# Multi-layer graph network forward pass over a dense 4096-node adjacency matrix

A Trainium2 kernel in raw Bass, and a series of changes to it. Each change is traced through the code, then its result is given.

The sync engine streams blocks of the adjacency matrix into four buffers `A`, the tensor engine forms products in PSUM, and the scalar, vector and pool engines turn them into each layer's output, all ordered by explicit semaphores. For the last layer the vector engine sorts up to 16 neighbour indices per row into `LST` and `IDX`. The pool engine then gathers rows of `table_d` into the two halves of `G`, one half per tile of 128 rows: eight gathers always, and eight spare ones in steps of two, issued only where a flag in `used` is set. The vector engine reduces each filled half by maximum into `V`, between maxima taken from PSUM into `OT`. `g_in` and `g_more` count landed gathers, `g_seen` counts spare steps dealt with, and `g_used` hands a half back to the pool engine.

## The inputs

The reference program's inputs, by name, type and shape:

~~~text
x: float32 [4096, 128]
adj: float32 [4096, 4096]
L0_gnn_W1: float32 [128, 128]
L0_gnn_f1: float32 [4096]
L0_gnn_W2: float32 [128, 128]
L0_gnn_f2: float32 [4096]
L1_gnn_ff0_w: float32 [2, 128, 128]
L1_gnn_ff1_w: float32 [2, 128, 128]
L1_gnn_attn_w: float32 [2, 256]
L1_gnn_g1: float32 [128]
L1_gnn_b1: float32 [128]
L1_gnn_g2: float32 [128]
L1_gnn_b2: float32 [128]
L2_gnn_W: float32 [128, 128]
L2_gnn_B: float32 [128]
L2_gnn_mu: float32 [1]
L2_gnn_sigma: float32 [1]
L3_gnn_weight: float32 [128, 128]
L3_gnn_bias: float32 [128]
~~~

## The kernel

This version passes the check below. Parts that the changes do not touch are left out, as marked.

~~~python
from contextlib import ExitStack
import concourse.bass as bass
from concourse import mybir
P = 128
N = 4096
NT = N // P
HALF = N // 2
BANK = 512
NBUF = 4
ITERS = HALF // BANK
SLOTS = 2
REST = 16
SPARE = 8
STEP = 2
QC = 1024
RANK = 200.0
SPREAD = 60.0
EPS = 1e-5
BIG = 3.4028234663852886e38
TINY = 1e-15
F32 = mybir.dt.float32
BF16 = mybir.dt.bfloat16
# ... lines 23 to 25 left out
ALU = mybir.AluOpType
ACT = mybir.ActivationFunctionType
AX = mybir.AxisListType
RMAX = bass.bass_isa.ReduceOp.max
# ... lines 30 to 33 left out
USES_POOL = USES_L3 + 2 * ITERS
L1_LOADS = 4 * 8
def program(nc, x, xT, adj, adjT, W1, f1, W2, f2, ff0, ff0T, ff1T, attc, g1, b1, g2, b2,
            L2W, L2B, mu, sigma, L3W, L3b, out, upto=9, spread=SPREAD, limit=0.0):
    with ExitStack() as ctx:
        def sb(name, shape, dt=F32):
            return ctx.enter_context(nc.sbuf_tensor(name, shape, dt))
        def sem(name):
            return ctx.enter_context(nc.semaphore(name))
        onehot_d = nc.dram_tensor("onehot_d", (SLOTS * NT * 2 * P, HALF // 4), F32, kind="Internal").ap()
        cand_d = nc.dram_tensor("cand_d", (P, NT * NT * 8), BF16, kind="Internal").ap()
        smax_d = nc.dram_tensor("smax_d", (2 * NT, P), F32, kind="Internal").ap()
        table_d = nc.dram_tensor("table_d", (N + P, P), F32, kind="Internal").ap()
        A = [sb(f"A{b}", [P, N]) for b in range(NBUF)]
        X = sb("X", [P, NT, P])
        V = sb("V", [P, NT, P])
        OT = sb("OT", [P, N])
        VS = sb("VS", [P, NBUF, 2, P])
# ... lines 52 to 56 left out
        RH = sb("RH", [P, 2 * P + 5])
# ... lines 58 to 64 left out
        REGION = 21184
        R = sb("R", [P, REGION])
        def region(at, words, dt=F32):
            v = R[:, at:at + words]
            return v if dt == F32 else v.bitcast(dt)
        PS = ctx.enter_context(nc.psum_tensor("PS", [P, 8 * BANK], F32))
        acc = PS[:, 0:4 * BANK]
        def bank(k, n=BANK):
            return PS[:, k * BANK:k * BANK + n]
# ... lines 74 to 151 left out
        g_more = [sem(f"g_more{w}") for w in range(2)]
        g_seen = [sem(f"g_seen{w}") for w in range(2)]
        g_used = [sem(f"g_used{w}") for w in range(2)]
        px_full = sem("px_full")
        px_free = sem("px_free")
# ... lines 157 to 163 left out
        block = ctx.enter_context(nc.Block())
        def settled(engine):
            engine.nop(nofuse=True)
        class Run:
            def __init__(self):
                self.n = 0
# ... lines 170 to 173 left out
        SB = region(8704, 2048, FP8).rearrange("p (w k n) -> p w k n", w=2, k=2)
# ... lines 175 to 178 left out
        HW = 2 * P + 5
# ... lines 180 to 183 left out
        QA = region(at, 6 * QC).rearrange("p (w k n) -> p w k n", w=3, k=2)
        QB = region(at + 6 * QC, 2 * QC).rearrange("p (k n) -> p k n", k=2)
        QT = region(at, 8 * QC).rearrange("p (k n) -> p k n", k=2)
        at += 8 * QC
        dst2 = region(at, 2 * NT).rearrange("p (t k) -> p t k", k=2)
        MX = region(at + 2 * NT, 2 * NT).rearrange("p (k t) -> p k t", k=2)
        MXT = region(at + 4 * NT, P)
        ext = region(at + 4 * NT + P, 16)
        at += 4 * NT + P + 16
        attw = region(at, 4)
        rden = region(at + 4, 16)
        assert at + 20 <= REGION
        Mt = VS[:, :, :, :].rearrange("p a b c -> p (a b c)").bitcast(BF16).rearrange("p (w n) -> p w n", w=2)
        SRv = SRt
        U = region(0, 8 * HALF).rearrange("p (w n) -> p w n", w=8)
        T = region(8 * HALF, 2 * HALF).rearrange("p (w n) -> p w n", w=2)
        BB = region(10 * HALF, P)
        DD = region(10 * HALF + P, 2 * P)
        OP = region(0, 3 * NT * P // 2, BF16).rearrange("p (e t c) -> p e t c", e=3, t=NT)
        OPw = region(0, 3 * NT * P // 2).rearrange("p (e t c) -> p e t c", e=3, t=NT)
        HOTW = HALF * SLOTS // 2
        pat = 3 * NT * P // 2
        cand2 = region(pat, 4096, BF16).rearrange("p (t n) -> p t n", t=NT)
        r1 = region(pat + 4096, 4096)
        G = region(pat + 8192, 2 * REST * P).rearrange("p (w k c) -> p w k c", w=2, k=REST)
        pat += 8192 + 2 * REST * P
        LST = region(pat, NT * REST).rearrange("p (t e) -> p t e", e=REST)
        IDX = region(pat + NT * REST, NT * REST, U32).rearrange("p (t e) -> p t e", e=REST)
        pat += 2 * NT * REST
        K1 = region(pat, 256)
        K2 = region(pat + 256, 256)
        segb = region(pat + 512, 256)
        segi = region(pat + 768, 256, I32)
        pat += 1024
        m8x = region(pat, 32)
        ixs = region(pat + 32, 2 * REST, U32).rearrange("p (w e) -> p w e", w=2)
        bad = region(pat + 64, 16)
        rowm = region(pat + 80, NT)
        assert pat + 80 + NT <= REGION
        steps = m8x.bitcast(I32)
        assert NT * REST // STEP <= 256
        lists_any, lists_all, used = K2[:, 0:NT * REST // STEP], segb[:, 0:NT * REST // STEP], segi[:, 0:NT * REST // STEP]
        e_t = region(0, 4 * BANK).rearrange("p (w n) -> p w n", w=4)
        r_t = region(4 * BANK, 4 * BANK).rearrange("p (w n) -> p w n", w=4)
        def v_of(p):
            return V[:, :, :] if p % 2 == 0 else Vb
        def swapped(p):
            return 1 if p >= 2 else 0
        def blk(h, it, b):
            return (16 * h + 8 * it + 2 * b) % NT
        NGRP = NBUF * 2 * SLOTS
        A_L1 = 2 * ITERS
        @block.sync
        def _(sp):
            sp.dma_start(xT_s[:, :], xT).then_inc(x_in, 16)
            sp.dma_start(X[:, :, :], x.rearrange("(t p) c -> p t c", p=P)).then_inc(x_in, 16)
            def load_A(u, b, j, h):
                sp.dma_start(A[b][:, :].rearrange("p (k n) -> p k n", k=2),
                             adjT[ds(j * P, 2 * P), ds(h * HALF, HALF)].rearrange("(k p) n -> p k n", p=P))\
                    .then_inc(a_in[b], 16)
            def load_V(b, j, v):
                sp.dma_start(VS[:, b, :, :], v[:, ds(j, 2), :]).then_inc(vs_in[b], 16)
            def product_loads(u0, v, swap, ready, units, aofs=0):
                for b in range(NBUF):
                    if aofs and b == 0:
                        sp.wait_ge(mask_made, L1_LOADS * 4)
                    sp.wait_ge(a_out[b], u0)
                    if units and b % 2 == 0:
                        sp.wait_ge(mk[b // 2], u0)
                    load_A(u0, b, blk(0, 0, b ^ swap), 0)
# ... lines 254 to 256 left out
                with sp.Fori(1, 2 * ITERS) as n:
                    h = sp.snap(n // ITERS)
                    first = sp.snap((n * 8 + h * 16) % NT, max_val=NT - 8)
                    for b in range(NBUF):
                        j = sp.snap(first + 2 * (b ^ swap), max_val=NT - 2)
                        sp.wait_ge(a_out[b], n + u0)
                        if units and b % 2 == 0:
# ... lines 264 to 280 left out
            def load_chunk(b, q, j0):
                sp.dma_start(A[b][:, :].rearrange("p (k n) -> p k n", k=4),
                             adjT[ds(j0 * P, 4 * P), ds(q * QC, QC)].rearrange("(k p) n -> p k n", p=P))\
                    .then_inc(a_in[b], 16)
            sp.wait_ge(flag_made, 1)
            flag = sp.value_load(ext[0:1, 12:13].bitcast(I32), min_val=0, max_val=1)
            for b in range(NBUF):
                sp.wait_ge(a_out[b], USES_L2)
            with sp.If(flag > 0):
                for k in range(2):
                    sp.dma_start(smax_d[k * NT:(k + 1) * NT, :].rearrange("t p -> p t"),
# ... lines 292 to 326 left out
            def finish(n):
                sp.wait_ge(x_ready, n)
                sp.dma_start(out.rearrange("(t p) c -> p t c", p=P), X[:, :, :]).then_inc(out_st, 16)
                sp.wait_ge(out_st, 16)
# ... lines 331 to 390 left out
        def _(pool):
            n = Run()
            def step(ins):
                n.n += 1
                ins.then_inc(consts, 1)
                pool.wait_ge(consts, n.n)
            step(pool.memset(ident[:, :], 0.0))
# ... lines 398 to 412 left out
            step(pool.memset(cols[:, 13:14], TINY))
            step(pool.iota(cols[:, 14:15].bitcast(I32), pattern=[[0, 1]], base=1, channel_multiplier=1))
            step(pool.tensor_copy(cols[:, 6:7], cols[:, 14:15].bitcast(I32)))
            pool.dma_start(Wt[:, 0, :], W1).then_inc(w_in, 16)
            pool.dma_start(Wt[:, 1, :], W2).then_inc(w_in, 16)
# ... lines 418 to 428 left out
            for p in range(4):
                with pool.Fori(0, 2 * ITERS) as n:
                    it = pool.snap(n + 2 * ITERS * p)
                    h = pool.snap(n // ITERS)
                    first = pool.snap((n * 8 + h * 16) % NT, max_val=NT - 8)
                    for w in range(2):
                        row = pool.snap(((first + 2 * ((2 * w) ^ swapped(p)) + p % 2) * 2 + h) * P, max_val=(2 * NT - 1) * P)
                        pool.wait_ge(y_act, 8 * it + (4 * w + 5))
                        pool.dma_start(onehot_d[ds(row, P), :], SBw[:, w, 0, :]).then_inc(s_st[w][0], 16)
# ... lines 438 to 451 left out
            pool.partition_all_reduce(ext[:, 4:8], ext[:, 0:4], P, RMAX).then_inc(ext_all, 1)
            with pool.Fori(0, 4) as q:
                for s in range(32):
                    pool.wait_ge(r_made, 64 * q + (2 * s + 2))
                    pool.wait_ge(mask_made, 32 * q + (s + 1))
                    pool.tensor_tensor(QA[:, s % 3, 1, :], QA[:, s % 3, 1, :], Mt[:, s % 2, :], ALU.mult)\
                        .then_inc(p_made[1], 1)
            if upto == 1:
                return
            pool.wait_ge(x_ready, 2)
            pool.tensor_copy(DD[:, 0:P], notid[:, :])
            pool.memset(DD[:, P:2 * P], 1.0).then_inc(dd_made, 1)
            with pool.Fori(0, 2 * ITERS) as n:
                for k in range(8):
                    b, jj = k // 2, k % 2
                    pool.wait_ge(u_made, 8 * n + (k + 1))
                    pool.wait_ge(n_made, 8 * n + k)
                    pool.tensor_tensor(T[:, k % 2, :], A[b][:, jj * HALF:(jj + 1) * HALF], U[:, k, :], ALU.mult)\
                        .then_inc(t_made, 1)
            if upto == 2:
                return
            for b in range(NBUF):
                pool.wait_ge(a_out[b], USES_L3)
            pool.iota(segi.rearrange("p (s e) -> p s e", e=8), pattern=[[P, NT], [0, 8]], base=0,
                      channel_multiplier=0).then_inc(seg_made, 1)
            pool.wait_ge(seg_made, 1)
            pool.tensor_copy(segb, segi).then_inc(seg_made, 1)
            pool.wait_ge(idx_made, 1)
            pool.partition_all_reduce(lists_all, lists_any, P, RMAX).then_inc(used_made, 1)
            pool.wait_ge(used_made, 1)
            pool.tensor_scalar(lists_all, lists_all, 0.0, None, ALU.is_gt).then_inc(used_made, 1)
            pool.wait_ge(used_made, 2)
            pool.tensor_copy(used, lists_all).then_inc(used_made, 1)
            pool.wait_ge(used_made, 3)
            pool.wait_ge(tab_out, 32)
            with pool.Fori(0, NT // 2) as n:
                for w in range(2):
                    pool.wait_ge(g_used[w], n)
                    pool.tensor_copy(ixs[:, w, :], IDX[:, ds(2 * n + w, 1), :].squeeze(1)).then_inc(ix_cp, 1)
                    pool.wait_ge(ix_cp, 2 * n + (w + 1))
                    settled(pool)
                    def gather(e, landed):
                        pool.indirect_dma_start(G[:, w, e, :], None, table_d,
                                                bass.IndirectOffsetOnAxis(ap=ixs[:, w, e:e + 1], axis=0))\
                            .then_inc(landed, 16)
                    for e in range(REST - SPARE):
                        gather(e, g_in[w])
                    for e in range(REST - SPARE, REST, STEP):
                        some = pool.value_load(used[0:1, ds(pool.snap((2 * n + w) * (REST // STEP) + e // STEP), 1)],
                                               min_val=0, max_val=1)
                        with pool.If(some > 0):
                            for i in range(STEP):
                                gather(e + i, g_more[w])
                            pool.sem_inc(g_seen[w], 1)
                        with pool.Else():
                            pool.memset(G[:, w, e:e + STEP, :], 0.0).then_inc(g_seen[w], 1)
            pool.wait_ge(bad_made, 1)
            pool.partition_all_reduce(bad[:, 4:5], bad[:, 0:1], P, RMAX).then_inc(bad_all, 1)
        @block.tensor
        def _(pe):
            ms = Run()
            drained = [0]
            def drain():
                pe.wait_ge(ms_free, ms.n)
                drained[0] = ms.n
            def misc(n=BANK):
                if ms.n - 3 > drained[0]:
                    pe.wait_ge(ms_free, ms.n - 3)
                k = 4 + ms.n % 4
                ms.n += 1
                return bank(k, n)
            def transposes(src):
                for g in range(8):
                    m = misc()
                    for k in range(4):
                        t = 4 * g + k
                        last = pe.transpose(m[:, k * P:(k + 1) * P], src(t), ident[:, :])
                    last.then_inc(ms_full, 1)
            def features(lhsT, rhs):
                for g in range(8):
                    m = misc()
                    for k in range(4):
                        last = pe.matmul(m[:, k * P:(k + 1) * P], lhsT(4 * g + k), rhs, start=True, stop=True)
                    last.then_inc(ms_full, 1)
# ... lines 536 to 552 left out
            UNIT_AT = {2 + 3 * s + 16 * w: (w, s) for w in range(2) for s in range(5)}
            def product(u0, aofs=0, p=None, weights=False):
                with pe.Fori(0, 2) as h:
                    pe.wait_ge(acc_free, 4 * (u0 // (2 * ITERS)) * 2 + 4 * h)
                    def one(it, first, last):
                        u = pe.snap(h * ITERS + it)
                        for b in range(NBUF):
# ... lines 560 to 562 left out
                            for m in range(8):
# ... lines 564 to 573 left out
                                if m == 7:
                                    ins.then_inc(a_out[b], 1)
                                if p is not None and 8 * b + m in UNIT_AT:
                                    unit_step(*UNIT_AT[8 * b + m], u + u0)
# ... lines 578 to 616 left out
            drain()
            def source_rows(q, k, used):
                pe.wait_ge(src_used, used)
                for e in range(2):
                    last = pe.matmul(bank(6 + e), SRv[:, k, :], OT[:, ds(q * QC + e * BANK, BANK)],
                                     start=True, stop=True)
                last.then_inc(src_full, 1)
            def region_of(k, it):
                r = 8 * k + it
                return PS[:, (r // 3) * BANK + (r % 3) * (P + 1):(r // 3) * BANK + (r % 3 + 1) * (P + 1)]
# ... lines 627 to 717 left out
        def _(act):
            ms = Run()
            def misc(n=BANK):
                ms.n += 1
                act.wait_ge(ms_full, ms.n)
                return bank(4 + (ms.n - 1) % 4, n)
            act.wait_ge(consts, 14)
            act.sem_inc(y_act, 1)
            def unit_chunk(w, s, it):
                act.wait_ge(y_done, 8 * it + (4 * w + s + 1))
                settled(act)
                if s == 0:
                    act.wait_ge(s_st[w][0], 16 * it)
                    settled(act)
                act.activation(SB[:, w, 0, s * BANK:(s + 1) * BANK], bank(4 + s % 2), ACT.Relu,
                               bias=cols[:, 7:8], saturate=False).then_inc(y_act, 1)
            def keep_cand(w, it, h, j):
                act.wait_ge(m8_done, 8 * it + (4 * w + 5))
                dst = cand.rearrange("p (h t) j e -> p h t j e", h=2)
                act.activation(dst[:, ds(h, 1), :, ds(j, 1), :], m8[:, w, :, :].unsqueeze(1), ACT.Copy)\
                    .then_inc(c_cp[w], 1)
# ... lines 739 to 756 left out
            def to_v(v, scale=None, last=True):
                for g in range(8):
# ... lines 759 to 762 left out
                    else:
                        for k in range(4):
                            t = 4 * g + k
                            ins = act.activation(v[:, t, :], m[:, k * P:(k + 1) * P], ACT.Copy,
                                                 scale=scale[:, t:t + 1])
                        ins.then_inc(ms_free, 1)
                act.wait_ge(ms_free, ms.n)
                act.sem_inc(v_ready, 1)
# ... lines 771 to 785 left out
            def std(n, slot=0):
                act.wait_ge(ln_var, n)
                act.activation(rstd[:, slot, :], rstd[:, slot, :], ACT.Sqrt).then_inc(ln_std, 1)
            def turned(dst, scale, bias):
                for g in range(8):
                    m = misc()
                    act.activation(dst[:, g * BANK:(g + 1) * BANK], m, ACT.Identity, scale=scale, bias=bias)\
                        .then_inc(ms_free, 1)
                act.wait_ge(ms_free, ms.n)
# ... lines 795 to 808 left out
            with act.Fori(0, 4) as q:
                for s in range(32):
                    j = act.snap((8 * q + s) % NT, max_val=NT - 1)
                    if s != 2:
                        act.wait_ge(p_used, 64 * q + (2 + 2 * s if s < 2 else 2 * s))
                    for k in range(2):
                        if s == 0:
# ... lines 816 to 821 left out
                        act.activation(QB[:, k, :], Bx[:, k, 1, :], ACT.Exp,
                                       bias=dst2[:, ds(j, 1), k:k + 1].squeeze(1)).then_inc(q_made, 1)
            for k in range(2):
                std(3 + k, k)
# ... lines 826 to 842 left out
            def guess(k, n, step):
                b, jj = k // 2, k % 2
                if step == 0:
                    act.wait_ge(s_made, 8 * n + (k + 1))
                    act.wait_ge(a_out[b], n + USES_L2)
                    act.activation(U[:, k, :], A[b][:, jj * HALF:(jj + 1) * HALF], ACT.Ln, bias=cols[:, 13:14])\
                        .then_inc(lnr, 1)
                else:
                    act.wait_ge(lnr, 8 * n + (k + 1))
                    act.activation(U[:, k, :], U[:, k, :], ACT.Exp, scale=-1.0).then_inc(u_made, 1)
            def weight(k, n, step):
                if step == 0:
                    act.wait_ge(n_made, 8 * n + (k + 2))
                    act.activation(U[:, k, :], U[:, k, :], ACT.Square, scale=cols[:, 11:12], bias=cols[:, 12:13])\
                        .then_inc(sq_made, 1)
                else:
                    act.wait_ge(sq_made, 8 * n + (k + 1))
                    act.activation(U[:, k, :], U[:, k, :], ACT.Exp, scale=-1.0).then_inc(e_made, 1)
            def guesses(first, n):
                for step in range(2):
                    for k in range(first, first + 4):
                        guess(k, n, step)
            def weights(first, n):
                for k in range(first, first + 4):
                    for step in range(2):
                        weight(k, n, step)
# ... lines 869 to 903 left out
        def _(dve):
            own = Run()
            ms = Run()
            lns = Run()
            def did(ins):
                own.n += 1
                ins.then_inc(dv, 1)
                return own.n
            def after(n):
                dve.wait_ge(dv, n)
# ... lines 914 to 949 left out
            def norm(src, slot, tiles=NT):
# ... lines 951 to 956 left out
                after(last)
                dve.tensor_scalar(rstd[:, slot, :], mv[:, slot, :, 1], EPS, None, ALU.add).then_inc(ln_var, 1)
                lns.n += 1
                dve.wait_ge(ln_std, lns.n)
# ... lines 961 to 965 left out
            def elu_end(dve, g, own, did, after):
                dve.wait_ge(e_exp, g + 1)
                dve.wait_ge(ms_free, 8 * 6 + 1 + NT + 1 + 16 + g + 1)
                e = e_t[:, g % 4, :]
                after(did(dve.scalar_tensor_tensor(out=e, in0=e, scalar=-1.0, in1=r_t[:, g % 4, :],
                                                   op0=ALU.add, op1=ALU.add)))
                v = V[:, 4 * (g % 8):4 * (g % 8) + 4, :]
                xx = X[:, 4 * (g % 8):4 * (g % 8) + 4, :]
                e = e.rearrange("p (t c) -> p t c", c=P)
                after(did(dve.scalar_tensor_tensor(out=xx, in0=e, scalar=0.5, in1=xx, op0=ALU.mult, op1=ALU.add)))
            def add_misc(n0):
                for g in range(8):
                    dve.wait_ge(ms_full, n0 + g + 1)
                    m = bank(4 + (n0 + g) % 4).rearrange("p (t c) -> p t c", c=P)
                    dve.tensor_tensor(X[:, 4 * g:4 * g + 4, :], X[:, 4 * g:4 * g + 4, :], m, ALU.add)\
                        .then_inc(ms_free, 1)
                dve.wait_ge(ms_free, n0 + 8)
# ... lines 983 to 988 left out
            def norm_to(dst, src, slot):
# ... lines 990 to 995 left out
                after(last)
                dve.tensor_scalar(rstd[:, slot, :], mv[:, slot, :, 1], EPS, None, ALU.add).then_inc(ln_var, 1)
                lns.n += 1
                dve.wait_ge(ln_std, lns.n)
# ... lines 1000 to 1031 left out
            with dve.If(flag > 0):
# ... lines 1033 to 1037 left out
                with dve.Fori(0, NT) as t:
                    dve.wait_ge(gen_row, 16 * t + 16)
                    for k in range(2):
                        c = 2 + t * 6 + 3 * k
                        dve.scalar_tensor_tensor(out=A[3][:, :], in0=A[0][:, :], scalar=0.0, in1=A[1 + k][:, :],
                                                 op0=ALU.is_gt, op1=ALU.mult).then_inc(gen_own, 1)
                        dve.wait_ge(gen_own, c + 1)
                        dve.tensor_reduce(ext[:, 13:14], A[3][:, :], AX.X, ALU.max).then_inc(gen_own, 1)
                        dve.wait_ge(gen_own, c + 2)
                        ins = dve.scalar_tensor_tensor(out=MX[:, k, ds(t, 1)], in0=ext[:, 13:14],
                                                       scalar=ext[:, 6 + k:7 + k],
                                                       in1=Hs[:, ds(t, 1), 2 * P + 2 + 2 * k:2 * P + 3 + 2 * k].squeeze(1),
                                                       op0=ALU.subtract, op1=ALU.max).then_inc(gen_own, 1)
                        dve.wait_ge(gen_own, c + 3)
                    dve.sem_inc(gen_used, 1)
# ... lines 1053 to 1060 left out
            def region_of(k, it):
                r = 8 * k + it
                return PS[:, (r // 3) * BANK + (r % 3) * (P + 1):(r // 3) * BANK + (r % 3 + 1) * (P + 1)]
            OTr = OT[:, :].rearrange("p (t c) -> p t c", c=P)
            def row_parts(q, general):
                for k in range(2):
# ... lines 1067 to 1070 left out
                    if general:
                        dve.wait_ge(smax_in, 32 * q + 32)
                        dve.tensor_tensor(b1_, src, b2_, ALU.add).then_inc(ch, 1)
                    else:
                        dve.tensor_scalar(b1_, src, ext[:, 4 + k:5 + k], None, ALU.add).then_inc(ch, 1)
                    dve.wait_ge(ch, 14 * q + (3 * k + 1))
                    dve.scalar_tensor_tensor(out=b2_, in0=b1_, scalar=0.01, in1=b1_, op0=ALU.mult, op1=ALU.max)\
# ... lines 1078 to 1085 left out
            def mask_of(q, s):
                b, w = (s // 4) % NBUF, s % 2
                if s % 4 == 0:
                    dve.wait_ge(a_in[b], 16 * (USES_L2 + s // 16 + 1) + 32 * q)
                dve.wait_ge(p_made[1], 32 * q + max(s - 1, 0))
                dve.tensor_scalar(Mt[:, w, :], A[b][:, (s % 4) * QC:(s % 4 + 1) * QC], 0.0, None, ALU.is_gt)\
                    .then_inc(mask_made, 1)
                dve.wait_ge(mask_made, 32 * q + (s + 1))
                if s < 8:
                    d = Mt[:, w, s * P:(s + 1) * P]
                    dve.tensor_tensor(d, d, identb[:, :], ALU.max).then_inc(ch, 1)
                    dve.wait_ge(ch, 14 * q + (7 + s))
            def chunks(general):
                row_parts(0, general)
                with dve.Fori(0, 4) as q:
                    for s in range(32):
# ... lines 1102 to 1104 left out
                        for k in range(2):
# ... lines 1106 to 1109 left out
                            dve.scalar_tensor_tensor(out=QA[:, w, k, :], in0=QA[:, w, k, :], scalar=1.0,
                                                     in1=QB[:, k, :], op0=ALU.min, op1=ALU.max).then_inc(r_made, 1)
                        dve.wait_ge(r_made, 64 * q + (2 * s + 1))
                        dve.tensor_tensor(QA[:, w, 0, :], QA[:, w, 0, :], Mt[:, s % 2, :], ALU.mult)\
# ... lines 1114 to 1121 left out
                    for k in range(2):
                        for it in range(8):
                            r = region_of(k, it)
                            dve.reciprocal(rden[:, 8 * k + it:8 * k + it + 1],
                                           r[:, P:P + 1] if k == 0 else r[:, 0:1]).then_inc(rd_made, 1)
                    for k in range(2):
                        for it in range(8):
# ... lines 1129 to 1131 left out
                            dve.scalar_tensor_tensor(out=dst[:, ds(8 * q + it, 1), :].squeeze(1),
                                                     in0=r[:, 0:P] if k == 0 else r[:, 1:P + 1],
                                                     scalar=rden[:, 8 * k + it:8 * k + it + 1],
                                                     in1=X[:, ds(8 * q + it, 1), :].squeeze(1),
                                                     op0=ALU.mult, op1=ALU.add).then_inc(att_out, 1)
                    dve.wait_ge(att_out, 16 * q + 16)
            with dve.If(flag > 0):
# ... lines 1139 to 1146 left out
            for g in range(16):
# ... lines 1148 to 1151 left out
                dve.tensor_scalar(e_t[:, g % 4, :], m, 0.0, None, ALU.min).then_inc(e_neg, 1)
                dve.tensor_scalar(r_t[:, g % 4, :], m, 0.0, None, ALU.max).then_inc(ms_free, 1)
                if g >= 1:
                    elu_end(dve, g - 1, own, did, after)
# ... lines 1156 to 1176 left out
            def newton(k, n):
                dve.wait_ge(t_made, 8 * n + (k + 1))
                dve.scalar_tensor_tensor(out=U[:, k, :], in0=T[:, k % 2, :], scalar=2.0, in1=U[:, k, :],
                                         op0=ALU.subtract, op1=ALU.mult).then_inc(n_made, 1)
            def cut(k, n):
# ... lines 1182 to 1187 left out
                if isinstance(n, int):
                    col, diag = (8 * n + k) % 16 * P, (n % 4) // 2 * P
                    d, dd = a[:, col:col + P], DD[:, diag:diag + P]
                else:
                    d = A[b][:, ds(dve.snap((n * 8 + k) % 16 * P + jj * HALF, max_val=31 * P), P)]
                    dd = DD[:, ds(dve.snap((n % 4) // 2 * P, max_val=P), P)]
                dve.tensor_tensor(d, d, dd, ALU.mult).then_inc(s_made, 1)
            for k in range(8):
# ... lines 1196 to 1198 left out
            with dve.Fori(0, 2 * ITERS - 1) as n:
                for k in range(8):
                    newton((k + 4) % 8, n if k < 4 else n + 1)
                    cut(k, n + 1)
            for k in range(4, 8):
# ... lines 1204 to 1209 left out
            own_l = [0]
            def lists(ins, n=None):
                own_l[0] += 1
                ins.then_inc(lw, 1)
                dve.wait_ge(lw, own_l[0] if n is None else n + own_l[0])
                if n is not None:
                    settled(dve)
            dve.wait_ge(cand_in, 16)
            dve.wait_ge(seg_made, 2)
            lists(dve.tensor_reduce(bad[:, 1:2], cand2.rearrange("p t (j e) -> p (t j) e", e=8)[:, :, 7], AX.X, ALU.max))
            lists(dve.memset(bad[:, 2:3], 0.0))
            base = own_l[0]
            STEPS = 9
            with dve.Fori(0, NT) as t:
                own_l[0] = base
                at_ = t * STEPS
                c = cand2[:, ds(t, 1), :].squeeze(1)
                lists(dve.scalar_tensor_tensor(out=K1, in0=c, scalar=0.0, in1=segb, op0=ALU.is_gt, op1=ALU.mult), at_)
                lists(dve.tensor_tensor(K1, K1, c, ALU.add), at_)
                lists(dve.max(m8x[:, 0:8], K1), at_)
                lists(dve.match_replace(out=K2, in_to_replace=m8x[:, 0:8], in_values=K1, imm_value=0.0), at_)
                lists(dve.max(m8x[:, 8:16], K2), at_)
                lists(dve.match_replace(out=K1, in_to_replace=m8x[:, 8:16], in_values=K2, imm_value=0.0), at_)
                lists(dve.max(m8x[:, 16:24], K1), at_)
                lists(dve.tensor_copy(LST[:, ds(t, 1), :].squeeze(1), m8x[:, 0:REST]), at_)
                lists(dve.tensor_tensor(bad[:, 2:3], bad[:, 2:3], m8x[:, REST:REST + 1], ALU.max), at_)
            own_l[0] = base + STEPS * NT
            flat = LST.rearrange("p t e -> p (t e)")
            tmp = r1[:, 0:NT * REST]
            lists(dve.tensor_scalar(tmp, flat, 0.0, float(N + 1), ALU.is_equal, ALU.mult))
            lists(dve.tensor_copy(lists_any.rearrange("p (t g) -> p t g", t=NT), LST[:, :, 0:REST:STEP]))
            dve.scalar_tensor_tensor(out=IDX.rearrange("p t e -> p (t e)"), in0=flat, scalar=-1.0, in1=tmp,
                                     op0=ALU.add, op1=ALU.add).then_inc(idx_made, 1)
            dve.memset(K1[:, 0:P], 0.0).then_inc(zero_made, 1)
            dve.wait_ge(v_ready, 8)
            dve.wait_ge(idx_made, 1)
            dve.wait_ge(part_a, 1)
            Vf = V[:, :, :].rearrange("p t c -> p (t c)")
            dve.tensor_tensor(r1, Vf, OP[:, 0, :, :].rearrange("p t c -> p (t c)"), ALU.subtract).then_inc(part_d, 1)
            dve.wait_ge(part_d, 1)
            dve.wait_ge(part_a, 2)
            dve.tensor_tensor(r1, r1, OP[:, 1, :, :].rearrange("p t c -> p (t c)"), ALU.subtract).then_inc(part_d, 1)
            dve.wait_ge(tab_out, 32)
            dve.wait_ge(ot_ready, 51)
            dve.wait_ge(v_ready, 8)
            after(did(dve.memset(OT[:, :], 0.0)))
            dve.sem_inc(px_free, 2)
            more = [dve.alloc_register(f"more{w}") for w in range(2)]
            for w in range(2):
                dve.reg_mov(more[w], 0)
            dve.wait_ge(used_made, 2)
            after(did(dve.tensor_reduce(rowm, lists_all.rearrange("p (t g) -> p t g", t=NT)[:, :, (REST - SPARE) // STEP:],
                                        AX.X, ALU.add)))
            after(did(dve.tensor_copy(steps, rowm)))
            def landed(t, w, r):
                dve.wait_ge(g_in[w], 16 * (REST - SPARE) * r + 16 * (REST - SPARE))
                dve.wait_ge(g_seen[w], SPARE // STEP * r + SPARE // STEP)
                cell = steps[0:1, t:t + 1] if isinstance(t, int) else steps[0:1, ds(t, 1)]
                taken = dve.value_load(cell, min_val=0, max_val=SPARE // STEP)
                dve.reg_add(more[w], more[w], dve.to_reg(dve.snap(taken * (16 * STEP))))
                with dve.If(taken > 0):
                    dve.wait_ge(g_more[w], more[w])
                    settled(dve)
                with dve.Else():
                    pass
            def greatest(t, w, part):
                c = slice(part * P // 4, (part + 1) * P // 4)
                v = V[:, t, c] if isinstance(t, int) else V[:, ds(t, 1), c].squeeze(1)
                ins = dve.tensor_reduce(v, G[:, w, :, c].rearrange("p k c -> p c k"), AX.X, ALU.max)
                if part == 3:
                    ins.then_inc(g_used[w], 1)
            with dve.Fori(0, 2 * ITERS) as n:
                half = OT[:, ds(n // ITERS * HALF, HALF)]
                for g in range(NGRP):
                    b = g // (2 * SLOTS)
                    full = 2 * SLOTS - 1
                    if g % (2 * SLOTS) == full:
                        dve.wait_ge(a_out[b], n + (USES_POOL + 1))
                    else:
                        dve.wait_ge(px_full, n * (NBUF * full) + (b * full + g % (2 * SLOTS) + 1))
                    dve.wait_ge(px_free, NGRP * n + (g + 2))
                    src = PS[:, 4 * (g % 2) * BANK:(4 * (g % 2) + 4) * BANK]
                    dve.tensor_tensor(half, half, src, ALU.max).then_inc(px_free, 1)
                    w = (g // 4 + 1) % 2
                    if g > 3:
                        t = dve.snap(4 * n + (g // 4 - 1))
                        if g % 4 == 0:
                            landed(t, w, dve.snap(2 * n + (g // 4 - 1) // 2))
                        greatest(t, w, g % 4)
                    else:
                        with dve.If(n > 0):
                            t = dve.snap((4 * n + (NT - 1)) % NT)
                            if g % 4 == 0:
                                landed(t, w, dve.snap((2 * n + (NT // 2 - 1)) % (NT // 2)))
                            greatest(t, w, g % 4)
                        with dve.Else():
                            pass
            landed(NT - 1, 1, NT // 2 - 1)
            for part in range(4):
                greatest(NT - 1, 1, part)
            dve.wait_ge(px_free, NGRP * 2 * ITERS + 2)
            for w in range(2):
                dve.wait_ge(g_used[w], NT // 2)
            dve.sem_inc(x_ready, 1)
            n_m = 162
            for g in range(8):
                dve.wait_ge(ms_full, n_m + g + 1)
                m = bank(4 + (n_m + g) % 4).rearrange("p (t c) -> p t c", c=P)
                dve.tensor_tensor(V[:, 4 * g:4 * g + 4, :], V[:, 4 * g:4 * g + 4, :], m, ALU.max)\
                    .then_inc(ms_free, 1)
            dve.wait_ge(ms_free, n_m + 8)
            after(did(dve.tensor_reduce(rowm, V[:, :, :], AX.X, ALU.max)))
            after(did(dve.tensor_reduce(bad[:, 3:4], rowm, AX.X, ALU.min)))
            after(did(dve.tensor_scalar(bad[:, 3:4], bad[:, 3:4], 0.0, None, ALU.is_equal)))
            after(did(dve.tensor_reduce(bad[:, 0:1], bad[:, 1:4], AX.X, ALU.max)))
            dve.sem_inc(bad_made, 1)
            dve.wait_ge(bad_all, 1)
            dve.tensor_scalar(bad[:, 8:9].bitcast(I32), bad[:, 4:5], limit, None, ALU.is_gt).then_inc(flag2, 1)
            dve.wait_ge(flag2, 1)
            flag = dve.value_load(bad[0:1, 8:9].bitcast(I32), min_val=0, max_val=1)
            with dve.If(flag > 0):
                tmpv = A[2][:, :].rearrange("p (c j) -> p c j", j=32)
                part = A[3][:, 0:P]
                msk = A[3][:, P:P + 32]
                has = A[3][:, 2 * P:2 * P + 1]
                hc = A[3][:, 2 * P + 1:2 * P + 2]
                with dve.Fori(0, NT) as t:
                    v = V[:, ds(t, 1), :].squeeze(1)
                    t0 = t * (5 * 4 * NT + 4)
                    dve.tensor_copy(v, K1[:, 0:P]).then_inc(dn, 1)
                    dve.memset(has, 0.0).then_inc(dn, 1)
                    with dve.Fori(0, 4 * NT) as c:
# ... lines 1342 to 1346 left out
                        dve.tensor_tensor(tmpv, A[0][:, :].rearrange("p (j c) -> p c j", c=P),
                                          msk.unsqueeze(1).broadcast_to([P, P, 32]), ALU.mult).then_inc(dn, 1)
                        dve.tensor_reduce(hc, msk, AX.X, ALU.max).then_inc(dn, 1)
                        dve.wait_ge(dn, c0 + 5)
                        dve.sem_inc(dn_used, 2)
                        dve.tensor_reduce(part, tmpv, AX.X, ALU.max).then_inc(dn, 1)
                        dve.tensor_tensor(has, has, hc, ALU.max).then_inc(dn, 1)
                        dve.wait_ge(dn, c0 + 7)
                        dve.tensor_tensor(v, v, part, ALU.max).then_inc(dnv, 1)
                        dve.wait_ge(dnv, t * (4 * NT) + c + 1)
                    t1 = t0 + 5 * 4 * NT
                    dve.tensor_scalar(has, has, -1.0, BIG, ALU.add, ALU.mult).then_inc(dn, 1)
                    dve.wait_ge(dn, t1 + 3)
                    dve.tensor_scalar(v, v, has, None, ALU.add).then_inc(dn, 1)
                    dve.wait_ge(dn, t1 + 4)
            with dve.Else():
                pass
            after(did(dve.tensor_tensor(X[:, :, :], X[:, :, :], V[:, :, :], ALU.add)))
            norm(X, 0)
            dve.sem_inc(x_ready, 1)
_INS = ["x", "xT", "adj", "adjT", "W1", "f1", "W2", "f2", "ff0", "ff0T", "ff1T", "attc", "g1", "b1", "g2", "b2",
# ... lines 1368 to 1372 left out
    def a(v):
        return np.asarray(v)
# ... lines 1375 to 1387 left out
def kernel(**inputs):
# ... lines 1389 to 1393 left out
    for name, v in laid_out(**inputs).items():
        arrays[f"in_{name}"] = np.ascontiguousarray(v)
        args.append(nc.dram_tensor(f"in_{name}", v.shape, mybir.dt.from_np(v.dtype), kind="ExternalInput").ap())
    args.append(nc.dram_tensor("out", (N, P), F32, kind="ExternalOutput").ap())
# ... lines 1398 to 1401 left out
~~~

## The check

Each version is built for the chip and then run in the instruction-level simulator with its race detector on. The run must end, and the outputs must be finite and agree with the reference within bounds. A version can fail by a data race (a PSUM bank conflict among them), a semaphore race, a deadlock, NaN or inf, wrong values, a read of memory that it has not written, or a refusal by the build. The simulator fills memory that was never written with NaN and refuses most reads of bytes that still belong to an earlier tile.

## Change 1, to the kernel above

~~~diff
--- before.py
+++ after.py
@@ -1258,26 +1258,6 @@
             for w in range(2):
                 dve.reg_mov(more[w], 0)
             dve.wait_ge(used_made, 2)
-            after(did(dve.tensor_reduce(rowm, lists_all.rearrange("p (t g) -> p t g", t=NT)[:, :, (REST - SPARE) // STEP:],
-                                        AX.X, ALU.add)))
-            after(did(dve.tensor_copy(steps, rowm)))
-            def landed(t, w, r):
-                dve.wait_ge(g_in[w], 16 * (REST - SPARE) * r + 16 * (REST - SPARE))
-                dve.wait_ge(g_seen[w], SPARE // STEP * r + SPARE // STEP)
-                cell = steps[0:1, t:t + 1] if isinstance(t, int) else steps[0:1, ds(t, 1)]
-                taken = dve.value_load(cell, min_val=0, max_val=SPARE // STEP)
-                dve.reg_add(more[w], more[w], dve.to_reg(dve.snap(taken * (16 * STEP))))
-                with dve.If(taken > 0):
-                    dve.wait_ge(g_more[w], more[w])
-                    settled(dve)
-                with dve.Else():
-                    pass
-            def greatest(t, w, part):
-                c = slice(part * P // 4, (part + 1) * P // 4)
-                v = V[:, t, c] if isinstance(t, int) else V[:, ds(t, 1), c].squeeze(1)
-                ins = dve.tensor_reduce(v, G[:, w, :, c].rearrange("p k c -> p c k"), AX.X, ALU.max)
-                if part == 3:
-                    ins.then_inc(g_used[w], 1)
             with dve.Fori(0, 2 * ITERS) as n:
                 half = OT[:, ds(n // ITERS * HALF, HALF)]
                 for g in range(NGRP):
@@ -1290,23 +1270,23 @@
                     dve.wait_ge(px_free, NGRP * n + (g + 2))
                     src = PS[:, 4 * (g % 2) * BANK:(4 * (g % 2) + 4) * BANK]
                     dve.tensor_tensor(half, half, src, ALU.max).then_inc(px_free, 1)
-                    w = (g // 4 + 1) % 2
-                    if g > 3:
-                        t = dve.snap(4 * n + (g // 4 - 1))
-                        if g % 4 == 0:
-                            landed(t, w, dve.snap(2 * n + (g // 4 - 1) // 2))
-                        greatest(t, w, g % 4)
-                    else:
-                        with dve.If(n > 0):
-                            t = dve.snap((4 * n + (NT - 1)) % NT)
-                            if g % 4 == 0:
-                                landed(t, w, dve.snap((2 * n + (NT // 2 - 1)) % (NT // 2)))
-                            greatest(t, w, g % 4)
-                        with dve.Else():
-                            pass
-            landed(NT - 1, 1, NT // 2 - 1)
-            for part in range(4):
-                greatest(NT - 1, 1, part)
+                    if g % 4 == 3:
+                        w = g // 4 % 2
+                        r = 2 * n + g // 8
+                        dve.wait_ge(g_in[w], 16 * (REST - SPARE) * (r + 1))
+                        dve.wait_ge(g_seen[w], SPARE // STEP * (r + 1))
+                        for e in reversed(range(REST - SPARE, REST, STEP)):
+                            some = dve.value_load(used[0:1, ds(dve.snap((2 * r + w) * (REST // STEP) + e // STEP), 1)],
+                                                  min_val=0, max_val=1)
+                            with dve.If(some > 0):
+                                dve.reg_add(more[w], more[w], 16 * STEP)
+                                if e == REST - SPARE:
+                                    dve.wait_ge(g_more[w], more[w])
+                            with dve.Else():
+                                pass
+                        dve.tensor_reduce(V[:, ds(4 * n + g // 4, 1), :].squeeze(1),
+                                          G[:, w, :, :].rearrange("p k c -> p c k"), AX.X, ALU.max)\
+                            .then_inc(g_used[w], 1)
             dve.wait_ge(px_free, NGRP * 2 * ITERS + 2)
             for w in range(2):
                 dve.wait_ge(g_used[w], NT // 2)
~~~

The change drops `landed`, `greatest` and the `rowm`/`steps` count, and instead reduces each tile of `G` whole at every fourth group, with the vector engine loading the flags in `used` itself. Two things are to be checked: whether `used` is fully written before the vector engine's `value_load` reads it, and whether the single wait on `g_more[w]` covers every spare gather issued for that tile.

`pool.tensor_copy(used, lists_all)` makes the third increment of `used_made`, and the pool engine passes `pool.wait_ge(used_made, 3)` before its gather loop. The vector engine waits only for 2, but each `value_load` follows `dve.wait_ge(g_seen[w], SPARE // STEP * (r + 1))`, and `g_seen[w]` rises only inside that gather loop. The write of `used` therefore precedes every read. For `g` of 3, 7, 11 and 15, `2 * r + w` is 4n to 4n + 3, the tile being reduced.

Each used step issues two gathers of 16 on `g_more[w]` and adds 32 to `more[w]`. The loop visits 14, 12, 10, 8, so the wait at 8 follows every addition. Step 8 is used whenever a later one is: entry 8 leads the second `dve.max`, and the kernel takes the leading entry as greatest, as its test of `m8x[:, REST:REST + 1]` shows. The pool engine refills that half only after `g_used[w]`, which this `tensor_reduce` raises. The wait thus covers exactly the gathers issued so far.

Verdict: it passes the check.

Result: the version passed the check.

## Change 2, on top of change 1

~~~diff
--- before.py
+++ after.py
@@ -220,7 +220,6 @@
         bad = region(pat + 64, 16)
         rowm = region(pat + 80, NT)
         assert pat + 80 + NT <= REGION
-        steps = m8x.bitcast(I32)
         assert NT * REST // STEP <= 256
         lists_any, lists_all, used = K2[:, 0:NT * REST // STEP], segb[:, 0:NT * REST // STEP], segi[:, 0:NT * REST // STEP]
         e_t = region(0, 4 * BANK).rearrange("p (w n) -> p w n", w=4)
@@ -479,10 +478,8 @@
             pool.wait_ge(idx_made, 1)
             pool.partition_all_reduce(lists_all, lists_any, P, RMAX).then_inc(used_made, 1)
             pool.wait_ge(used_made, 1)
-            pool.tensor_scalar(lists_all, lists_all, 0.0, None, ALU.is_gt).then_inc(used_made, 1)
+            pool.tensor_scalar(used, lists_all, 0.0, None, ALU.is_gt).then_inc(used_made, 1)
             pool.wait_ge(used_made, 2)
-            pool.tensor_copy(used, lists_all).then_inc(used_made, 1)
-            pool.wait_ge(used_made, 3)
             pool.wait_ge(tab_out, 32)
             with pool.Fori(0, NT // 2) as n:
                 for w in range(2):
~~~

The change removes the `steps` view and has the pool engine's `is_gt` comparison write its result directly into `used`, without the separate `tensor_copy`. Two things are to be checked: whether the comparison leaves integer 0 or 1 in `used` for each `value_load`, and whether every remaining wait on `used_made` matches the two increments now made and orders the reads of `used` after its write.

`used` is a slice of `segi`, which is declared `I32`, and `ALU.is_gt` yields 0 or 1, both exact as integers. The version it starts from already had the pool engine write float `lists_all` into integer `used`, and the vector engine makes its own flag by an `is_gt` into `bad[:, 8:9].bitcast(I32)` before a `value_load` bounded by 1. The words are free as well: the vector engine waits for `seg_made` at 2, after `segi` was copied to `segb`, long before it raises `idx_made`, which the pool engine awaits. Each load finds 0 or 1.

`used_made` now rises to 1 at `partition_all_reduce` and to 2 at the comparison. The pool engine waits for 1, so `lists_all` is complete when compared, and for 2 before its gather loop loads any flag. The vector engine's `dve.wait_ge(used_made, 2)` stands before its loop and now means that `used` itself is written. Both targets are reachable, and both readers come after the write. Removing the name `steps` removes no instruction.

Verdict: it passes the check.

Result: the version passed the check.

## Change 3, on top of change 1

This one passes the check and is taken as given; a later change starts from it.

~~~diff
--- before.py
+++ after.py
@@ -1258,6 +1258,26 @@
             for w in range(2):
                 dve.reg_mov(more[w], 0)
             dve.wait_ge(used_made, 2)
+            after(did(dve.tensor_reduce(rowm, lists_all.rearrange("p (t g) -> p t g", t=NT)[:, :, (REST - SPARE) // STEP:],
+                                        AX.X, ALU.add)))
+            after(did(dve.tensor_copy(steps, rowm)))
+            def landed(t, w, r):
+                dve.wait_ge(g_in[w], 16 * (REST - SPARE) * r + 16 * (REST - SPARE))
+                dve.wait_ge(g_seen[w], SPARE // STEP * r + SPARE // STEP)
+                cell = steps[0:1, t:t + 1] if isinstance(t, int) else steps[0:1, ds(t, 1)]
+                taken = dve.value_load(cell, min_val=0, max_val=SPARE // STEP)
+                dve.reg_add(more[w], more[w], dve.to_reg(dve.snap(taken * (16 * STEP))))
+                with dve.If(taken > 0):
+                    dve.wait_ge(g_more[w], more[w])
+                    settled(dve)
+                with dve.Else():
+                    pass
+            def greatest(t, w, part):
+                c = slice(part * P // 4, (part + 1) * P // 4)
+                v = V[:, t, c] if isinstance(t, int) else V[:, ds(t, 1), c].squeeze(1)
+                ins = dve.tensor_reduce(v, G[:, w, :, c].rearrange("p k c -> p c k"), AX.X, ALU.max)
+                if part == 3:
+                    ins.then_inc(g_used[w], 1)
             with dve.Fori(0, 2 * ITERS) as n:
                 half = OT[:, ds(n // ITERS * HALF, HALF)]
                 for g in range(NGRP):
~~~

## Change 4, on top of change 2

~~~diff
--- before.py
+++ after.py
@@ -1277,8 +1277,7 @@
                                                   min_val=0, max_val=1)
                             with dve.If(some > 0):
                                 dve.reg_add(more[w], more[w], 16 * STEP)
-                                if e == REST - SPARE:
-                                    dve.wait_ge(g_more[w], more[w])
+                                dve.wait_ge(g_more[w], more[w])
                             with dve.Else():
                                 pass
                         dve.tensor_reduce(V[:, ds(4 * n + g // 4, 1), :].squeeze(1),
~~~

The change makes the vector engine wait on `g_more[w]` after each used spare step, still visited from last to first, instead of only at the first spare step. Two things are to be checked: whether the last wait made before `tensor_reduce` reaches the full count of gathers issued so far into that half of `G`, and whether no read depends on an intermediate value of `g_more[w]`.

The loop visits steps 14, 12, 10, 8, and `more[w]` grows by 32 at each used step. Entry 8 leads the second `dve.max`, so step 8 is used whenever any spare step is, and its wait comes last with every addition made. The final wait before `tensor_reduce` therefore reaches the full count.

`g_seen[w]` at `SPARE // STEP * (r + 1)` means the pool engine has already issued all spare gathers of the tile. Suppose that the first tile with `w` = 0 to use any spare step uses exactly steps 8 and 10: four gathers may be in flight on `g_more[0]`, worth 64. The vector engine skips 14 and 12, adds 32 at step 10, and waits for 32. Either pair of gathers can supply that 32. The Trainium skill's "DMA: Bandwidth & Descriptors" says that with two DMAs in flight on one semaphore, a later one's early completions can fill an earlier one's count.

That intermediate wait names no definite event, which is a semaphore race. Nothing reads `G` until the last wait reaches 64, so a chip would not be harmed; only the check's rule is broken.

Verdict: it fails with a semaphore race.

Result: the version failed with a semaphore race.

~~~text
SemaphoreRace: DVE (I-12447) waits for semaphore $194 g_more0 >= 32, which can be met by Pool (I-1765) (incremented it to 16), Pool (I-1768) (incremented it to 32) and also by Pool (I-1792) (incremented it to 48), Pool (I-1795) (incremented it to 64): on hardware the wait may pass after either.
~~~

## Change 5, on top of change 2

~~~diff
--- before.py
+++ after.py
@@ -1272,7 +1272,7 @@
                         r = 2 * n + g // 8
                         dve.wait_ge(g_in[w], 16 * (REST - SPARE) * (r + 1))
                         dve.wait_ge(g_seen[w], SPARE // STEP * (r + 1))
-                        for e in reversed(range(REST - SPARE, REST, STEP)):
+                        for e in range(REST - SPARE, REST, STEP):
                             some = dve.value_load(used[0:1, ds(dve.snap((2 * r + w) * (REST // STEP) + e // STEP), 1)],
                                                   min_val=0, max_val=1)
                             with dve.If(some > 0):
~~~

The change visits the spare steps in ascending instead of descending order, leaving the wait on `g_more[w]` under the test `e == REST - SPARE`. Two things are to be checked: whether `more[w]` already counts every used step of the tile when that wait is made, and whether `more[w]` at the end of each tile equals the total that the pool engine's gathers add to `g_more[w]`.

`dve.wait_ge(g_more[w], more[w])` stands under `if e == REST - SPARE:`, which is step 8, and ascending order visits step 8 first. At that moment `more[w]` has gained 32 for this tile, whatever steps 10, 12 and 14 hold. The preceding wait on `g_seen[w]` shows that the pool engine has issued the gathers of all used steps. Where the first tile with `w` = 0 to use any spare step uses exactly steps 8 and 10, `g_more[0]` is to receive 64 from four gathers, and the vector engine waits for 32. The gathers of either step can supply it; the Trainium skill's "DMA: Bandwidth & Descriptors" describes this mixing of counts when in-flight DMAs share a semaphore. This is a semaphore race.

Steps 10 to 14 still add 32 each when used, so `more[w]` does equal the pool engine's total, 64 in that case, at the end of the tile. It is never awaited there. `tensor_reduce` then reads all 16 rows of `G[:, w, :, :]`, some possibly still landing, which is a second, real fault. The ambiguous wait comes earlier in the vector engine's program and is met first.

Verdict: it fails with a semaphore race.

Result: the version failed with a semaphore race.

~~~text
SemaphoreRace: DVE (I-12405) waits for semaphore $194 g_more0 >= 32, which can be met by Pool (I-1765) (incremented it to 16), Pool (I-1768) (incremented it to 32) and also by Pool (I-1792) (incremented it to 48), Pool (I-1795) (incremented it to 64): on hardware the wait may pass after either.
~~~

## Change 6, on top of change 3

~~~diff
--- before.py
+++ after.py
@@ -1295,13 +1295,12 @@
                         r = 2 * n + g // 8
                         dve.wait_ge(g_in[w], 16 * (REST - SPARE) * (r + 1))
                         dve.wait_ge(g_seen[w], SPARE // STEP * (r + 1))
-                        for e in reversed(range(REST - SPARE, REST, STEP)):
+                        for e in range(REST - SPARE, REST, STEP):
                             some = dve.value_load(used[0:1, ds(dve.snap((2 * r + w) * (REST // STEP) + e // STEP), 1)],
                                                   min_val=0, max_val=1)
                             with dve.If(some > 0):
                                 dve.reg_add(more[w], more[w], 16 * STEP)
-                                if e == REST - SPARE:
-                                    dve.wait_ge(g_more[w], more[w])
+                                dve.wait_ge(g_more[w], more[w])
                             with dve.Else():
                                 pass
                         dve.tensor_reduce(V[:, ds(4 * n + g // 4, 1), :].squeeze(1),
~~~

The change visits the spare steps in ascending order and waits on `g_more[w]` after every used step instead of only at the first spare step. Two things are to be checked: whether the partial waits are safe when gathers of several steps are in flight on one semaphore, and whether the last wait before `tensor_reduce` covers all spare gathers issued for that tile.

`dve.wait_ge(g_seen[w], SPARE // STEP * (r + 1))` precedes the flag loop, and the pool engine raises `g_seen[w]` for a used step only after issuing both its gathers. All used steps of the tile are thus issued on `g_more[w]` before the first partial wait. Where the first tile with `w` = 0 to use any spare step uses exactly steps 8 and 10, four gathers of 16 head for a total of 64. The vector engine takes step 8, sets `more[0]` to 32 and waits for 32.

Step 8's two gathers can meet that, and so can step 10's, or a mixture of partial completions. The Trainium skill's "DMA: Bandwidth & Descriptors" says that with two DMAs in flight on one semaphore, a later one's early completions can fill an earlier one's count. The partial wait is a semaphore race.

At step 10 `more[0]` becomes 64 and the second wait needs all four gathers. The last used step always carries the full total, so `tensor_reduce` reads complete rows. `G` is not read between the waits, so a chip would come to no harm; the check's semaphore rule is what breaks.

Verdict: it fails with a semaphore race.

Result: the version failed with a semaphore race.

~~~text
SemaphoreRace: DVE (I-12411) waits for semaphore $194 g_more0 >= 32, which can be met by Pool (I-1767) (incremented it to 16), Pool (I-1770) (incremented it to 32) and also by Pool (I-1794) (incremented it to 48), Pool (I-1797) (incremented it to 64): on hardware the wait may pass after either.
~~~
